# Reordered weight-split look-ahead across sweep boundaries, with semaphore waits moved to loop ends in the LoRA MLP stage

A Trainium2 kernel in raw Bass, reviewed for correctness before it was run.

## The reference

~~~python
import numpy as np
import jax
import jax.numpy as jnp
def _softmax(x, axis=-1):
    return jax.nn.softmax(x, axis=axis)
def _gelu(x):
    return jax.nn.gelu(x, approximate=True)
def _silu(x):
    return jax.nn.silu(x)
def _sigmoid(x):
    return jax.nn.sigmoid(x)
def _layernorm(x, axis=-1, eps=1e-05):
    m = jnp.mean(x, axis=axis, keepdims=True)
    v = jnp.var(x, axis=axis, keepdims=True)
    return (x - m) / jnp.sqrt(v + eps)
def _scatter_add(tgt, idx, src, axis=0):
    return tgt.at[idx].add(src)
def _segment_sum(src, seg, n):
    return jax.ops.segment_sum(src, seg, n)
kernel_name = 'mk_cond_resid_d2_seqx_r4_2b70ec'
def setup_inputs(seed: int=0):
    np.random.seed(seed)
    _w = jnp.asarray
    def _rec_inputs():
        import jax
        import jax.numpy as jnp
        _rk = jax.random.key(seed)
        x = -0.0003929 + 0.9999 * jax.random.normal(jax.random.fold_in(_rk, 1), (32, 64, 1024), jnp.float32)
        _lenS = 64 - jax.random.randint(jax.random.fold_in(_rk, 7), (32,), 0, max(1, 64 // 4) + 1, jnp.int32)
        _lenS2 = 64 - jax.random.randint(jax.random.fold_in(_rk, 8), (32,), 0, max(1, 64 // 4) + 1, jnp.int32)
        itok_B_8_3872 = jax.random.randint(jax.random.fold_in(_rk, 11), (32,), 8, 3873, jnp.int32)
        itok_B_2_6 = jax.random.randint(jax.random.fold_in(_rk, 12), (32,), 2, 7, jnp.int32)
        return (x, itok_B_8_3872, itok_B_2_6)
    x, itok_B_8_3872, itok_B_2_6 = _rec_inputs()
    def _L0_cond_setup():
        import math
        import jax, jax.numpy as jnp
        import numpy as np
        H, N, B, L = (64, 64, 16, 1024)
        DT_MIN, DT_MAX = (0.001, 0.1)
        def _get_kernel(log_dt, C, log_A_real, A_imag, length):
            Cc = C[..., 0] + 1j * C[..., 1]
            dt = jnp.exp(log_dt)
            A = -jnp.exp(log_A_real) + 1j * A_imag
            dtA = A * dt[:, None]
            P = dtA[:, :, None] * jnp.arange(length, dtype=jnp.float32)
            Cs = Cc * (jnp.exp(dtA) - 1.0) / A
            K = 2.0 * jnp.einsum('hn,hnl->hl', Cs, jnp.exp(P)).real
            return K
        key = jax.random.key(seed)
        ks = jax.random.split(key, 6)
        u = jax.random.normal(ks[0], (B, H, L), dtype=jnp.float32)
        length = jax.random.randint(ks[1], (B,), 0, L)
        log_dt = jax.random.uniform(ks[2], (H,), dtype=jnp.float32) * (math.log(DT_MAX) - math.log(DT_MIN)) + math.log(DT_MIN)
        C = jax.random.normal(ks[3], (H, N, 2), dtype=jnp.float32)
        log_A_real = jnp.log(0.5 * jnp.ones((H, N), dtype=jnp.float32))
        A_imag = math.pi * jnp.broadcast_to(jnp.arange(N, dtype=jnp.float32), (H, N))
        D = jax.random.normal(ks[4], (H,), dtype=jnp.float32)
        return {'u': u, 'length': length, 'log_dt': log_dt, 'C': C, 'log_A_real': log_A_real, 'A_imag': A_imag, 'D': D}
    _L0_cond_all = _L0_cond_setup()
    _L0_cond_in = {k: v for k, v in _L0_cond_all.items() if k in ('log_dt', 'C', 'log_A_real', 'A_imag', 'D')}
    del _L0_cond_all
    def _L1_cond_setup():
        import jax, jax.numpy as jnp
        import numpy as np
        B, N, H, F = (4, 128, 1024, 2752)
        L, R, RANK = (1, 16, 16)
        SCALE = 0.5
        key = jax.random.key(seed)
        ks = jax.random.split(key, 12)
        nrm = lambda k, shape, fan: jax.random.normal(k, shape, jnp.float32) * fan ** (-0.5)
        inp = {'x': jax.random.normal(ks[0], (B, N, H), jnp.float32), 'W_gate': nrm(ks[1], (F, H), H), 'W_up': nrm(ks[2], (F, H), H), 'W_down': nrm(ks[3], (H, F), F), 'A_gate': nrm(ks[4], (L, R, RANK, H), H), 'B_gate': nrm(ks[5], (L, R, F, RANK), RANK), 'A_up': nrm(ks[6], (L, R, RANK, H), H), 'B_up': nrm(ks[7], (L, R, F, RANK), RANK), 'A_down': nrm(ks[8], (L, R, RANK, F), F), 'B_down': nrm(ks[9], (L, R, H, RANK), RANK), 'lora_indices': jax.random.randint(ks[10], (B,), 0, R), 'layer_idx': 0}
        return inp
    _L1_cond_all = _L1_cond_setup()
    _L1_cond_in = {k: v for k, v in _L1_cond_all.items() if k in ('W_gate', 'W_up', 'W_down', 'A_gate', 'B_gate', 'A_up', 'B_up', 'A_down', 'B_down')}
    del _L1_cond_all
    return {'x': x, 'itok_B_8_3872': itok_B_8_3872, 'itok_B_2_6': itok_B_2_6, 'L0_cond_log_dt': _L0_cond_in['log_dt'], 'L0_cond_C': _L0_cond_in['C'], 'L0_cond_log_A_real': _L0_cond_in['log_A_real'], 'L0_cond_A_imag': _L0_cond_in['A_imag'], 'L0_cond_D': _L0_cond_in['D'], 'L1_cond_W_gate': _L1_cond_in['W_gate'], 'L1_cond_W_up': _L1_cond_in['W_up'], 'L1_cond_W_down': _L1_cond_in['W_down'], 'L1_cond_A_gate': _L1_cond_in['A_gate'], 'L1_cond_B_gate': _L1_cond_in['B_gate'], 'L1_cond_A_up': _L1_cond_in['A_up'], 'L1_cond_B_up': _L1_cond_in['B_up'], 'L1_cond_A_down': _L1_cond_in['A_down'], 'L1_cond_B_down': _L1_cond_in['B_down']}
def reference(x, itok_B_8_3872, itok_B_2_6, L0_cond_log_dt, L0_cond_C, L0_cond_log_A_real, L0_cond_A_imag, L0_cond_D, L1_cond_W_gate, L1_cond_W_up, L1_cond_W_down, L1_cond_A_gate, L1_cond_B_gate, L1_cond_A_up, L1_cond_B_up, L1_cond_A_down, L1_cond_B_down):
    import jax
    import jax.numpy as jnp
    def _L0_cond_ref(u, length, log_dt, C, log_A_real, A_imag, D):
        import math
        import jax, jax.numpy as jnp
        import numpy as np
        H, N, B, L = (64, 64, 16, 1024)
        DT_MIN, DT_MAX = (0.001, 0.1)
        def _get_kernel(log_dt, C, log_A_real, A_imag, length):
            Cc = C[..., 0] + 1j * C[..., 1]
            dt = jnp.exp(log_dt)
            A = -jnp.exp(log_A_real) + 1j * A_imag
            dtA = A * dt[:, None]
            P = dtA[:, :, None] * jnp.arange(length, dtype=jnp.float32)
            Cs = Cc * (jnp.exp(dtA) - 1.0) / A
            K = 2.0 * jnp.einsum('hn,hnl->hl', Cs, jnp.exp(P)).real
            return K
        Bq, Hq, Lq = u.shape
        mask = (jnp.arange(Lq) < length[:, None]).astype(u.dtype)
        u_m = u * mask[:, None, :]
        kernel = _get_kernel(log_dt, C, log_A_real, A_imag, Lq)
        n = 2 * Lq
        k_f = jnp.fft.rfft(kernel, n=n)
        u_f = jnp.fft.rfft(u_m, n=n)
        y = jnp.fft.irfft(u_f * k_f, n=n)[..., :Lq]
        y = y + u_m * D[:, None]
        return y * mask[:, None, :]
    def _L1_cond_ref(x, W_gate, W_up, W_down, A_gate, B_gate, A_up, B_up, A_down, B_down, lora_indices, layer_idx):
        import jax, jax.numpy as jnp
        import numpy as np
        B, N, H, F = (4, 128, 1024, 2752)
        L, R, RANK = (1, 16, 16)
        SCALE = 0.5
        def lora_add(base, inp, A, B):
            Ab = A[layer_idx][lora_indices]
            Bb = B[layer_idx][lora_indices]
            t = jnp.einsum('bri,bni->bnr', Ab, inp)
            return base + jnp.einsum('bor,bnr->bno', Bb, t) * SCALE
        gate = lora_add(jnp.einsum('bnh,fh->bnf', x, W_gate), x, A_gate, B_gate)
        up = lora_add(jnp.einsum('bnh,fh->bnf', x, W_up), x, A_up, B_up)
        act = jax.nn.silu(gate) * up
        down = lora_add(jnp.einsum('bnf,hf->bnh', act, W_down), act, A_down, B_down)
        return down
    x = x + _L0_cond_ref(x, itok_B_8_3872, L0_cond_log_dt, L0_cond_C, L0_cond_log_A_real, L0_cond_A_imag, L0_cond_D)
    x = x + _L1_cond_ref(x, L1_cond_W_gate, L1_cond_W_up, L1_cond_W_down, L1_cond_A_gate, L1_cond_B_gate, L1_cond_A_up, L1_cond_B_up, L1_cond_A_down, L1_cond_B_down, itok_B_2_6, 0)
    return x
_drawn_inputs = setup_inputs
def setup_inputs(seed=0):
    import zlib
    import numpy as np
    out = dict(_drawn_inputs(seed))
    spreads = {'L0_cond_log_A_real': (-0.6931471824645996, 0.2)}
    factors = {}
    for name, (base, spread) in spreads.items():
        noise = np.random.default_rng([zlib.crc32(name.encode()), seed]).standard_normal(out[name].shape)
        drawn = base * np.exp(spread * noise) if base else spread * noise
        out[name] = jnp.asarray(drawn.astype(out[name].dtype))
    for name, factor in factors.items():
        out[name] = (out[name] * factor).astype(out[name].dtype)
    return out
~~~

## The kernel before

This version passed the check below.

Parts that the change does not touch are left out, as marked.

~~~python
from contextlib import ExitStack
import numpy as np
import concourse.bass as bass
from concourse import mybir
F32 = mybir.dt.float32
F32R = mybir.dt.float32r
I32 = mybir.dt.int32
ALU = mybir.AluOpType
ACT = mybir.ActivationFunctionType
P = 128
B, H, L = 32, 64, 1024
F = 2752
R, RANK = 16, 16
C = L // P
G = 8
BG = B // G
SW = 4
T = B * H // SW
HB = H * BG
FT = F // P
FR = F - FT * P
KT = FT + 1
NS = 64
NA = 32
KPAD = P + L
HG = 8
NG = H // HG
NTT = 4
NCV = 4
GU0 = 3
TD0 = GU0 + 2 * FT
DN0 = TD0 + 3
UNITS = DN0 + 3 * C
NSLOT = 3
UW = 10
assert UNITS % NSLOT == 0 and GU0 % NSLOT == 0 and (2 * FT) % 6 == 0
GUT = C + 1
TDT = (8, 8, 6)
DNT = (8, 8, 7)
EV_TG, EV_TU, EV_L, EV_GU, EV_TD, EV_Y = 0, 1, 2, 3, 3 + FT, 5 + FT
EVS = EV_Y + C
HIS = 4 + FT
SIL = 2 + FT
GATHERS = 17
ACS = 1 + FT
CA, CB, CPOS, CMASK, CPH, CAL, CBE, CNAL = 0, 32, 64, 72, 80, 81, 82, 83
NC_ = 84
MAGIC = 12582912.0
TWO_PI = 6.283185307179586
PI_A = 6.28125
PI_B = 1014 / 2 ** 19
PI_C = TWO_PI - PI_A - PI_B
LN_A = 0.693359375
LN_B = 0.6931471805599453 - LN_A
SIN_SCALE = float(np.nextafter(np.float32(TWO_PI), np.float32(0)))
def build(nc, xt_d, xn_d, idx_d, len_d, par_d, cst_d, wgu_d, wl_d, bgu_d, wd_d, wdl_d, bd_d,
          ag_d, au_d, ad_d, out_d):
    k_d = nc.dram_tensor("k_pad", [H, KPAD], F32, kind="Internal")
    x1_d = nc.dram_tensor("x1_keep", [P, G, C, HB], F32, kind="Internal").ap()
    bgs_d = nc.dram_tensor("bgu_sel", [SW, FT + 1, P, 2 * P], F32, kind="Internal").ap()
    bds_d = nc.dram_tensor("bd_sel", [SW, C, P, 2, P], F32, kind="Internal").ap()
    ags_d = nc.dram_tensor("a_gate_sel", [SW, P, C * P], F32, kind="Internal").ap()
    aus_d = nc.dram_tensor("a_up_sel", [SW, P, C * P], F32, kind="Internal").ap()
    ads_d = nc.dram_tensor("a_down_sel", [SW, P, KT * P], F32, kind="Internal").ap()
    k_ap = k_d.ap()
    with ExitStack() as ctx:
        START = (nc.sbuf_base + 31) // 32 * 32
        ARENA = 206 * 1024
        ctx.enter_context(nc.sbuf_tensor("arena", [P, ARENA], mybir.dt.uint8))
# ... lines 70 to 77 left out
        common = Region(START)
        raw = common.take("raw", [NSLOT, UW * P])
        whi = common.take("whi", [NSLOT, UW * P], F32R)
        wlo = common.take("wlo", [NSLOT, UW * P], F32R)
        cst = common.take("cst", [NC_])
        idx = common.take("idx", [2 * B], I32)
# ... lines 84 to 93 left out
        zero = a.take("zero", [P])
        sm = {n: a.take("sm_" + n, [2 * H if n in ("z", "ek", "er", "ep", "es") else H]) for n in (
            "z", "ek", "er", "ep", "es", "dre", "dim", "r", "rc", "v", "kk", "cs", "sn", "ed", "er1", "ei",
            "nr", "ni", "u1", "u2", "u3", "u4", "ar", "den", "c1", "c2")}
# ... lines 98 to 118 left out
        ps = [ctx.enter_context(nc.psum_tensor(f"ps{i}", [P, 512], F32)) for i in range(8)]
        def sem(name):
            return ctx.enter_context(nc.semaphore(name))
# ... lines 122 to 141 left out
        s_bg = sem("s_bg")
        s_al = sem("s_al")
        s_acp = sem("s_acp")
        s_ast = sem("s_ast")
        s_raw = [sem(f"s_raw{i}") for i in range(NSLOT)]
        s_whi = sem("s_whi")
        s_wlo = sem("s_wlo")
        s_unit = sem("s_unit")
        s_ev = sem("s_ev")
        s_hi = sem("s_hi")
        s_sil = sem("s_sil")
# ... lines 153 to 157 left out
        s_xres = [sem(f"s_xres{i}") for i in range(2)]
        s_out = [sem(f"s_out{i}") for i in range(2)]
        block = ctx.enter_context(nc.Block())
        @block.sync
        def _(sp):
# ... lines 163 to 183 left out
            with sp.Fori(1, NG) as g:
                sp.wait_ge(s_kst, 16 * (g + 1))
                for i in range(HG):
                    sp.wait_ge(s_conv, HG * g + i - NTT + 1)
                    toeplitz(HG * g + i, i % NTT)
                    if i % NTT == 0:
                        sp.wait_ge(s_x1, HG * g + i - NTT)
                        residual(2 * g + i // NTT, i // NTT)
            def load(j, m, first, second, n0):
                slot = m % NSLOT
                if n0 is not None:
                    sp.wait_ge(s_wlo, n0 - NSLOT + 1)
                for dst, src in (first, second):
                    sp.dma_start(raw[:, slot, dst[0] * P:dst[1] * P], src).then_inc(s_raw[slot], 16)
            def head_units(j, n0):
                sp.wait_ge(s_bg, 16 * GATHERS * (j + 1))
                for m, src in ((0, ags_d), (1, aus_d)):
                    load(j, m, ((0, 4), src[j, :, 0:4 * P]), ((4, 8), src[j, :, 4 * P:8 * P]),
                         None if n0 is None else n0 + m)
                load(j, 2, ((0, 8), wl_d), ((8, 10), bgs_d[j, FT]), None if n0 is None else n0 + 2)
            def body_units(j):
                n0 = UNITS * j
                with sp.Fori(0, FT // 3) as t:
                    for q in range(6):
                        half = q % 2
                        load(j, GU0 + q,
                             ((0, 8), wgu_d[3 * t + q // 2, :, half * C * P:(half + 1) * C * P]),
                             ((8, 9), bgs_d[j, 3 * t + q // 2, :, half * P:(half + 1) * P]),
                             n0 + GU0 + 6 * t + q)
                k0 = 0
                for u, k in enumerate(TDT):
                    load(j, TD0 + u, ((0, 4), ads_d[j, :, k0 * P:(k0 + 4) * P]),
                         ((4, k), ads_d[j, :, (k0 + 4) * P:(k0 + k) * P]), n0 + TD0 + u)
                    k0 += k
                with sp.Fori(0, C) as c:
                    for u in range(3):
                        n = n0 + DN0 + 3 * c + u
                        if u < 2:
                            load(j, DN0 + u, ((0, 4), wd_d[c, :, u * 8 * P:(u * 8 + 4) * P]),
                                 ((4, 8), wd_d[c, :, (u * 8 + 4) * P:(u + 1) * 8 * P]), n)
                        else:
                            load(j, DN0 + u, ((0, 5), wd_d[c, :, 16 * P:21 * P]),
                                 ((5, 7), bds_d[j, c].rearrange("p g n -> p (g n)")), n)
            sp.wait_ge(s_ast, 16 * 3 * SW)
            head_units(0, None)
            with sp.Fori(0, SW - 1) as j:
                body_units(j)
                head_units(j + 1, UNITS * (j + 1))
            body_units(SW - 1)
        @block.gpsimd
        def _(pool):
            pool.memset(zero[:, :], 0.0).then_inc(s_zero, 1)
            pool.wait_ge(s_idx, 16)
            pool.wait_ge(s_xt, 16 * 4)
            def gather_b(j):
                pool.dma_start(bds_d[j, :, 0:FR, :, :], wdl_d).then_inc(s_bg, 16)
                for b8 in range(8):
                    r = pool.value_load(idx[0:1, bass.ds(8 * j + b8, 1)], min_val=0, max_val=R - 1)
                    pool.dma_start(bgs_d[j, :, b8 * RANK:(b8 + 1) * RANK, :], bgu_d[r]).then_inc(s_bg, 16)
                    p0 = FR + (b8 % BG) * RANK
                    pool.dma_start(bds_d[j, :, p0:p0 + RANK, b8 // BG, :], bd_d[r]).then_inc(s_bg, 16)
            gather_b(0)
            for m, (src, dst, kt) in enumerate(((ag_d, ags_d, C), (au_d, aus_d, C), (ad_d, ads_d, KT))):
                if m:
                    pool.wait_ge(s_ast, 16 * SW * m)
                pool.dma_start(a_all[:, 0:kt, :], src).then_inc(s_al, 16)
                pool.wait_ge(s_al, 16 * (m + 1))
                with pool.Fori(0, SW) as j:
                    pool.wait_ge(s_ast, 16 * (SW * m + j))
                    sel = a_sel[:, 0:kt * P].rearrange("p (k n) -> p k n", n=P)
                    for b8 in range(8):
                        r = pool.value_load(idx[0:1, bass.ds(8 * j + b8, 1)], min_val=0, max_val=R - 1)
                        pool.tensor_copy(sel[:, :, b8 * RANK:(b8 + 1) * RANK],
                                         a_all[:, 0:kt, bass.ds(r * RANK, RANK)]).then_inc(s_acp, 1)
                    pool.wait_ge(s_acp, 8 * (SW * m + j + 1))
                    pool.wait_ge(s_al, 16 * (m + 1))
                    pool.dma_start(dst[j], a_sel[:, 0:kt * P]).then_inc(s_ast, 16)
            pool.wait_ge(s_ast, 16 * 3 * SW)
            pool.wait_ge(s_x1, H)
            for j in range(SW):
                pool.dma_start(x1_d[:, 2 * j:2 * j + 2],
                               xt[:, 2 * j:2 * j + 2].rearrange("p g c h b -> p g c (h b)")).then_inc(s_x1st, 16)
            with pool.Fori(1, SW) as j:
                pool.wait_ge(s_bg, 16 * GATHERS * j)
                pool.wait_ge(s_x1st, 16 * SW)
                gather_b(j)
        @block.tensor
        def _(pe):
            def k_group(g):
                pe.wait_ge(s_tab, g + 1)
                for i in range(HG):
                    last = nc.tensor.matmul(ps[7][0:NA, i * NA:(i + 1) * NA], tb["gg"][:, i, :], tb["e2"][:, i, :],
                                            start=True, stop=True)
                last.then_inc(s_kmm, 1)
            def conv(h, slot, wait, first=False):
                pe.wait_ge(s_tt[slot], wait)
                if not first:
                    pe.wait_ge(s_cev, h - NCV + 1)
                for d in range(C):
                    mov = xt[:, :, 0:C - d, h, :].rearrange("p g c b -> p c g b")
                    last = nc.tensor.matmul(ps[slot][:, d * B:C * B], tt[:, slot, d * P:(d + 1) * P], mov,
                                            start=(d == 0), stop=(d == C - 1), skip_group_check=True)
                last.then_inc(s_conv, 1)
            k_group(0)
            k_group(1)
            pe.wait_ge(s_xt, 16 * 4)
            for h in range(NTT):
                conv(h, h, 16, first=True)
            for h in range(NTT, HG):
                conv(h, h % NTT, 32)
            k_group(2)
            with pe.Fori(1, NG - 2) as g:
                for i in range(HG):
                    conv(HG * g + i, i % NTT, 16 * (2 * g + i // NTT + 1))
                k_group(g + 2)
            for g in (NG - 2, NG - 1):
                for i in range(HG):
                    conv(HG * g + i, i % NTT, 16 * (2 * g + i // NTT + 1))
            def passes(out, slot, k, hi, lo, start, stop, rows=P):
                w_hi = whi[0:rows, slot, k * P:(k + 1) * P]
                w_lo = wlo[0:rows, slot, k * P:(k + 1) * P]
                nc.tensor.matmul(out, w_hi, hi, start=start, stop=False, skip_group_check=True)
                nc.tensor.matmul(out, w_hi, lo, start=False, stop=False, skip_group_check=True)
                return nc.tensor.matmul(out, w_lo, hi, start=False, stop=stop, skip_group_check=True)
            def x_tiles(bank, slot, stop):
                for k in range(C):
                    last = passes(ps[bank][:, :], slot, k, xhi[:, k, :], xlo[:, k, :], k == 0, stop and k == C - 1)
                return last
            def sweep(j):
                n0 = UNITS * j
                for m in range(2):
                    pe.wait_ge(s_wlo, n0 + m + 1)
                    for k in range(C):
                        if m == 0:
                            pe.wait_ge(s_xlo, C * j + k + 1)
                        last = passes(ps[m][:, :], m, k, xhi[:, k, :], xlo[:, k, :], k == 0, k == C - 1)
                    last.then_inc(s_unit, 1)
                pe.wait_ge(s_wlo, n0 + 3)
                x_tiles(2, 2, False)
                pe.wait_ge(s_t, 3 * j + 2)
                passes(ps[2][:, :], 2, 8, tghi[:, 0, :], tglo[:, 0, :], False, False)
                passes(ps[2][:, :], 2, 9, tghi[:, 1, :], tglo[:, 1, :], False, True).then_inc(s_unit, 1)
                with pe.Fori(0, FT // 3) as t:
                    for q in range(6):
                        bank, slot = (GU0 + q) % 6, q % NSLOT
                        pe.wait_ge(s_wlo, n0 + GU0 + 6 * t + q + 1)
                        if q % 2 == 0:
                            pe.wait_ge(s_ev, EVS * j + 3 * t + q // 2 + 1)
                        x_tiles(bank, slot, False)
                        passes(ps[bank][:, :], slot, C, tghi[:, q % 2, :], tglo[:, q % 2, :],
                               False, True).then_inc(s_unit, 1)
                k0 = 0
                for u, kt in enumerate(TDT):
                    pe.wait_ge(s_wlo, n0 + TD0 + u + 1)
                    pe.wait_ge(s_act, ACS * j + min(k0 + kt + 1, ACS))
                    for k in range(kt):
                        kk, rows = k0 + k, P if k0 + k < FT else FR
                        last = passes(ps[6][:, :], u, k, acthi[0:rows, kk, :], actlo[0:rows, kk, :],
                                      kk == 0, kk == FT, rows)
                    last.then_inc(s_unit, 1)
                    k0 += kt
                def output(c, bank):
                    for u, kt in enumerate(DNT):
                        pe.wait_ge(s_wlo, n0 + DN0 + 3 * c + u + 1)
                        if u == 0:
                            pe.wait_ge(s_ev, EVS * j + EV_Y + c - 1)
                        for k in range(min(kt, FT - 8 * u)):
                            last = passes(ps[bank][:, :], u, k, acthi[:, 8 * u + k, :], actlo[:, 8 * u + k, :],
                                          u + k == 0, False)
                        if u == 2:
                            pe.wait_ge(s_t, 3 * j + 3)
                            for g in range(2):
                                cols = slice(g * HB, (g + 1) * HB)
                                last = passes(ps[bank][:, cols], u, 5 + g, acthi[:, FT, cols], actlo[:, FT, cols],
                                              False, True)
                        last.then_inc(s_unit, 1)
                with pe.Fori(0, C // 2) as c2:
                    output(2 * c2, 7)
                    output(2 * c2 + 1, 6)
            with pe.Fori(0, SW) as j:
                sweep(j)
        @block.scalar
        def _(act):
            act.wait_ge(s_small, 1)
            nc.scalar.activation(sm["sn"][:, :], sm["r"][:, :], ACT.Sin, scale=SIN_SCALE).then_inc(s_smallA, 1)
            nc.scalar.activation(sm["cs"][:, :], sm["rc"][:, :], ACT.Sin, scale=SIN_SCALE).then_inc(s_smallA, 1)
            def tables(g):
                act.wait_ge(s_arg, g + 1)
                nc.scalar.activation(tb["m1"][:], tb["q1"][:], ACT.Exp).then_inc(s_trig, 1)
                nc.scalar.activation(tb["m2"][:], tb["q2"][:], ACT.Exp).then_inc(s_trig, 1)
                nc.scalar.activation(tb["s1"][:], tb["f"][:], ACT.Sin, scale=SIN_SCALE).then_inc(s_trig, 1)
                nc.scalar.activation(tb["co1"][:], tb["fc"][:], ACT.Sin, scale=SIN_SCALE).then_inc(s_trig, 1)
                nc.scalar.activation(tb["s2"][:], tb["f3"][:], ACT.Sin, scale=SIN_SCALE).then_inc(s_trig, 1)
                act.wait_ge(s_ksb, g + 1)
                dst = k_ap[bass.ds(HG * g, HG), P:KPAD].rearrange("h (a b) -> a h b", b=NA)
                act.dma_start(dst, ksb[0:NA, :, :]).then_inc(s_kst, 16)
                act.wait_ge(s_kst, 16 * (g + 1))
            with act.Fori(0, NG) as g:
                tables(g)
            def split_hi(unit, m, cols, first=False):
                loads, n = unit
                slot = m % NSLOT
                act.wait_ge(s_raw[slot], loads)
                if not first:
                    act.wait_ge(s_unit, n - NSLOT + 1)
                nc.scalar.activation(whi[:, slot, 0:cols * P], raw[:, slot, 0:cols * P], ACT.Copy).then_inc(s_whi, 1)
            def unit(j, m, t=0):
                return (UNITS // NSLOT * 32 * j + 32 * (m // NSLOT + 1) + 64 * t, UNITS * j + m + 6 * t)
            def t_hi(j, e):
                act.wait_ge(s_ev, EVS * j + e + 1)
                nc.scalar.activation(tghi[:, e, :], atmp[:, e, :], ACT.Copy).then_inc(s_hi, 1)
            def act_hi(j, ev, k, slot, rows=P):
                act.wait_ge(s_ev, ev + 1)
                nc.scalar.activation(acthi[0:rows, bass.ds(k, 1), :].rearrange("p a n -> p (a n)"),
                                     atmp[0:rows, slot, :], ACT.Copy).then_inc(s_hi, 1)
            def x_hi(c, src):
                nc.scalar.activation(xhi[:, c, :], src, ACT.Copy).then_inc(s_xhi, 1)
            def x1_chunk(j, c):
                return x1_d[:, bass.ds(2 * j, 2), c, :]
            def by_group(tile):
                return tile.rearrange("p (g n) -> p g n", g=2)
            def residual_in(j, c):
                act.wait_ge(s_ev, EVS * j + (EV_Y + c - 1 if c >= 2 else 0))
                act.dma_start(by_group(xres[:, c % 2, :]), x1_chunk(j, c)).then_inc(s_xres[c % 2], 16)
            def next_x_in(j, c):
                act.wait_ge(s_xlo, C * (j + 1) + max(c - 1, 0))
                act.dma_start(by_group(xstage[:, c % 2, :]), x1_chunk(j + 1, c)).then_inc(s_xst[c % 2], 16)
            def store(j, c):
                act.wait_ge(s_ev, EVS * j + EV_Y + c + 1)
                act.dma_start(out_d[:, bass.ds(2 * j, 2), c, :],
                              by_group(ostage[:, c % 2, :])).then_inc(s_out[c % 2], 16)
            def steps_gu(j, t, look):
                for q in range(6):
                    m = GU0 + 1 + q
                    look(m + 2, t)
                    act.wait_ge(s_unit, UNITS * j + m + 6 * t)
                    i3, bank = q // 2, (GU0 + q) % 6
                    if q % 2 == 0:
                        nc.scalar.activation(sg[:, i3, :], ps[bank][:, :], ACT.Silu).then_inc(s_sil, 1)
                    else:
                        act_hi(j, EVS * j + EV_GU + 3 * t + i3, 3 * t + i3, i3)
            def sweep(j, last):
                def look(m, t=0):
                    if m < UNITS:
                        cols = (GUT if m < TD0 else TDT[m - TD0] if m < DN0 else DNT[(m - DN0) % 3])
                        cols = UW if m == 2 else C if m < 2 else cols
                        split_hi(unit(j, m, t), m, cols)
                    elif not last:
                        split_hi(unit(j + 1, m - UNITS), m, C)
                look(2)
                act.wait_ge(s_unit, UNITS * j + 1)
                look(3)
                t_hi(j, 0)
                look(4)
                t_hi(j, 1)
                look(5)
                act.wait_ge(s_unit, UNITS * j + 3)
                nc.scalar.activation(sg[0:FR, 2, :], ps[2][0:FR, :], ACT.Silu).then_inc(s_sil, 1)
                nc.scalar.activation(upc[0:FR, :], ps[2][FR:P, :], ACT.Copy).then_inc(s_sil, 1)
                act.wait_ge(s_x1st, 16 * SW)
                act_hi(j, EVS * j + EV_L, FT, 2, FR)
                with act.Fori(0, FT // 3 - 1) as t:
                    steps_gu(j, t, look)
                steps_gu(j, FT // 3 - 1, lambda m, t: look(m + 6 * t))
                for m in (46, 47, 48):
                    look(m + 2)
                act.wait_ge(s_ev, EVS * j + EV_TD + 2)
                nc.scalar.activation(acthi[FR:P, FT, :], atmp[FR:P, 0, :], ACT.Copy).then_inc(s_hi, 1)
                for c in range(2):
                    residual_in(j, c)
                    if not last:
                        next_x_in(j, c)
                for c in range(C):
                    look(DN0 + 3 * c + 3)
                    if c:
                        store(j, c - 1)
                    if c and c + 1 < C:
                        residual_in(j, c + 1)
                        if not last:
                            next_x_in(j, c + 1)
                    if not last:
                        act.wait_ge(s_xst[c % 2], 16 * (C // 2) * j + 16 * (c // 2 + 1))
                        x_hi(c, xstage[:, c % 2, :])
                    for m in range(DN0 + 3 * c + 4, min(DN0 + 3 * c + 6, UNITS + 2)):
                        look(m)
                store(j, C - 1)
            act.wait_ge(s_x1, H)
            act.wait_ge(s_ast, 16 * 3 * SW)
            for c in range(C):
                x_hi(c, xt[:, 0:2, c, :, :].rearrange("p g h b -> p g (h b)"))
                if c < 2:
                    split_hi(unit(0, c), c, C, first=True)
            with act.Fori(0, SW - 1) as j:
                sweep(j, False)
            sweep(SW - 1, True)
            for i in range(2):
                act.wait_ge(s_out[i], 16 * SW * C // 2)
        @block.vector
        def _(dve):
            V = nc.vector
            count = [0]
            def link(ins):
                count[0] += 1
                ins.then_inc(s_chain, 1)
                dve.wait_ge(s_chain, count[0])
            dve.wait_ge(s_in, 16 * 3)
            def exp(dst, z, n):
                k, r, p, s = (sm[x][:, 0:n] for x in ("ek", "er", "ep", "es"))
                link(V.tensor_scalar(p, z, 88.0, -87.0, ALU.min, ALU.max))
                link(V.tensor_scalar(k, p, 1.4426950408889634, MAGIC, ALU.mult, ALU.add))
                link(V.tensor_scalar(k, k, MAGIC, None, ALU.subtract))
                link(V.scalar_tensor_tensor(r, k, -LN_A, p, ALU.mult, ALU.add))
                link(V.scalar_tensor_tensor(r, k, -LN_B, r, ALU.mult, ALU.add))
                link(V.tensor_scalar(p, r, 1.0 / 5040, 1.0 / 720, ALU.mult, ALU.add))
                for f in (120, 24, 6, 2, 1):
                    link(V.tensor_tensor(p, p, r, ALU.mult))
                    link(V.tensor_scalar(p, p, 1.0 / f, None, ALU.add))
                link(V.tensor_tensor(p, p, r, ALU.mult))
                link(V.tensor_scalar(p, p, 1.0, None, ALU.add))
                link(V.tensor_scalar(s, k, 127.0, None, ALU.add))
                link(V.tensor_copy(eki[:, 0:n], s))
                link(V.tensor_scalar(eki[:, 0:n], eki[:, 0:n], 23, None, ALU.logical_shift_left))
                link(V.tensor_tensor(dst, p, eki[:, 0:n].bitcast(F32), ALU.mult))
            dt, are = sm["z"][:, 0:H], sm["z"][:, H:2 * H]
            exp(sm["z"][:, :], par[:, 0:2, :].rearrange("p a h -> p (a h)"), 2 * H)
            link(V.tensor_scalar(sm["ar"][:], are, -1.0, None, ALU.mult))
            link(V.tensor_tensor(sm["dre"][:], sm["ar"][:], dt, ALU.mult))
            link(V.tensor_tensor(sm["dim"][:], par[:, 2, :], dt, ALU.mult))
            kk, v, r, rc = (sm[x][:] for x in ("kk", "v", "r", "rc"))
            link(V.tensor_scalar(kk, sm["dim"][:], 1.0 / TWO_PI, MAGIC, ALU.mult, ALU.add))
            link(V.tensor_scalar(kk, kk, MAGIC, None, ALU.subtract))
            link(V.scalar_tensor_tensor(v, kk, -PI_A, sm["dim"][:], ALU.mult, ALU.add))
            link(V.scalar_tensor_tensor(v, kk, -PI_B, v, ALU.mult, ALU.add))
            link(V.scalar_tensor_tensor(v, kk, -PI_C, v, ALU.mult, ALU.add))
            link(V.tensor_scalar(v, v, 1.0 / TWO_PI, None, ALU.mult))
            link(V.tensor_scalar(kk, v, MAGIC, MAGIC, ALU.add, ALU.subtract))
# ... lines 520 to 558 left out
            STEPS = 18
# ... lines 560 to 605 left out
            k_out(0, False)
            tables(1, True)
            k_out(1, True)
            dve.wait_ge(s_xt, 16 * 4)
            with dve.Fori(0, NG - 2) as g:
                for i in range(NTT):
                    evacuate(HG * g + i, i, 0, 16 * (g + 1))
                tables(g + 2, True)
                for i in range(NTT, HG):
                    evacuate(HG * g + i, i % NTT, 1, 16 * (g + 1))
                k_out(g + 2, True)
            with dve.Fori(NG - 2, NG) as g:
                for i in range(HG):
                    evacuate(HG * g + i, i % NTT, i // NTT, 16 * (g + 1))
            def split_lo(n, m, cols):
                slot = m % NSLOT
                dve.wait_ge(s_whi, n + 1)
                V.tensor_tensor(wlo[:, slot, 0:cols * P], raw[:, slot, 0:cols * P],
                                whi[:, slot, 0:cols * P].bitcast(F32), ALU.subtract).then_inc(s_wlo, 1)
            def x_lo(n, c, src):
                dve.wait_ge(s_xhi, n)
                V.tensor_tensor(xlo[:, c, :], src, xhi[:, c, :].bitcast(F32), ALU.subtract).then_inc(s_xlo, 1)
            lmask = cst[:, CMASK:CMASK + 8].rearrange("p (g b) -> p g b", g=2)
            def evac_t(j, m):
                dve.wait_ge(s_unit, UNITS * j + m + 1)
                for g in range(2):
                    cols = slice(g * HB, (g + 1) * HB)
                    ins = V.tensor_tensor(atmp[:, m, cols].rearrange("p (h b) -> p h b", b=BG),
                                          ps[m][:, cols].rearrange("p (h b) -> p h b", b=BG),
                                          lmask[:, g:g + 1, :].broadcast_to([P, H, BG]), ALU.mult)
                ins.then_inc(s_ev, 1)
                dve.wait_ge(s_hi, HIS * j + m + 1)
                V.tensor_tensor(tglo[:, m, :], atmp[:, m, :], tghi[:, m, :].bitcast(F32),
                                ALU.subtract).then_inc(s_t, 1)
            def act_lo(hi_count, k, slot, rows=P):
                dve.wait_ge(s_hi, hi_count)
                one = bass.ds(k, 1)
                V.tensor_tensor(actlo[0:rows, one, :].rearrange("p a n -> p (a n)"), atmp[0:rows, slot, :],
                                acthi[0:rows, one, :].rearrange("p a n -> p (a n)").bitcast(F32),
                                ALU.subtract).then_inc(s_act, 1)
            def steps_gu(j, t, look):
                for q in range(6):
                    m = GU0 + 1 + q
                    look(m + 2, t)
                    if q % 2:
                        i3, bank = q // 2, (GU0 + q) % 6
                        dve.wait_ge(s_unit, UNITS * j + m + 6 * t)
                        dve.wait_ge(s_sil, SIL * j + 2 + 3 * t + i3 + 1)
                        V.tensor_tensor(atmp[:, i3, :], sg[:, i3, :], ps[bank][:, :], ALU.mult).then_inc(s_ev, 1)
                        act_lo(HIS * j + 3 + 3 * t + i3 + 1, 3 * t + i3, i3)
            def sweep(j, last):
                def look(m, t=0):
                    if m < UNITS:
                        cols = (GUT if m < TD0 else TDT[m - TD0] if m < DN0 else DNT[(m - DN0) % 3])
                        cols = UW if m == 2 else C if m < 2 else cols
                        split_lo(UNITS * j + m + 6 * t, m, cols)
                    elif not last:
                        split_lo(UNITS * j + m, m, C)
                look(2)
                look(3)
                evac_t(j, 0)
                look(4)
                evac_t(j, 1)
                look(5)
                dve.wait_ge(s_sil, SIL * j + 2)
                V.tensor_tensor(atmp[0:FR, 2, :], sg[0:FR, 2, :], upc[0:FR, :], ALU.mult).then_inc(s_ev, 1)
                act_lo(HIS * j + 3, FT, 2, FR)
                with dve.Fori(0, FT // 3 - 1) as t:
                    steps_gu(j, t, look)
                steps_gu(j, FT // 3 - 1, lambda m, t: look(m + 6 * t))
                for m in (46, 47, 48):
                    look(m + 2)
                dve.wait_ge(s_unit, UNITS * j + DN0)
                for g in range(2):
                    rows, cols = slice(g * FR, (g + 1) * FR), slice(g * HB, (g + 1) * HB)
                    V.tensor_tensor(atmp[FR:P, 0, cols].rearrange("p (h b) -> p h b", b=BG),
                                    ps[6][rows, cols].rearrange("p (h b) -> p h b", b=BG),
                                    lmask[rows, g:g + 1, :].broadcast_to([FR, H, BG]), ALU.mult).then_inc(s_ev, 1)
                dve.wait_ge(s_hi, HIS * j + HIS)
                V.tensor_tensor(actlo[FR:P, FT, :], atmp[FR:P, 0, :], acthi[FR:P, FT, :].bitcast(F32),
                                ALU.subtract).then_inc(s_t, 1)
                for c in range(C):
                    if not last:
                        x_lo(C * (j + 1) + c + 1, c, xstage[:, c % 2, :])
                    for m in range(DN0 + 3 * c + 1, DN0 + 3 * c + 4):
                        if m + 2 < UNITS + 2:
                            look(m + 2)
                    dve.wait_ge(s_unit, UNITS * j + DN0 + 3 * c + 3)
                    dve.wait_ge(s_xres[c % 2], 16 * (C // 2) * j + 16 * (c // 2 + 1))
                    dve.wait_ge(s_out[c % 2], 16 * (C // 2) * j + 16 * (c // 2))
                    V.tensor_tensor(ostage[:, c % 2, :], ps[7 - c % 2][:, :], xres[:, c % 2, :],
                                    ALU.add).then_inc(s_ev, 1)
            dve.wait_ge(s_x1, H)
            for c in range(C):
                x_lo(c + 1, c, xt[:, 0:2, c, :, :].rearrange("p g h b -> p g (h b)"))
                if c < 2:
                    split_lo(c, c, C)
            with dve.Fori(0, SW - 1) as j:
                sweep(j, False)
            sweep(SW - 1, True)
def constants():
    p = np.arange(P)
    cst = np.zeros((P, NC_), np.float32)
    cst[:, CA:CA + NA] = NA * np.arange(NA)
    cst[:, CB:CB + NA] = np.arange(NA)
    cst[:, CPOS:CPOS + C] = P * np.arange(C)[None, :] + p[:, None]
    cst[:, CMASK:CMASK + 8] = 0.5 * (p[:, None] // RANK == np.arange(8)[None, :])
    cst[:, CPH] = np.where(p < NS, 0.25, 0.0)
    cst[:, CAL] = np.where(p < NS, 2.0, 0.0)
    cst[:, CBE] = np.where(p < NS, 0.0, -2.0)
    cst[:, CNAL] = -cst[:, CAL]
    return cst
def layouts(x, itok_B_8_3872, itok_B_2_6, L0_cond_log_dt, L0_cond_C, L0_cond_log_A_real, L0_cond_A_imag,
            L0_cond_D, L1_cond_W_gate, L1_cond_W_up, L1_cond_W_down, L1_cond_A_gate, L1_cond_B_gate,
            L1_cond_A_up, L1_cond_B_up, L1_cond_A_down, L1_cond_B_down):
    c = np.ascontiguousarray
    a = {}
    xs = np.asarray(x).reshape(G, BG, H, C, P).transpose(4, 0, 3, 2, 1)
    a["xt"] = c(xs[::-1])
    a["xn"] = c(xs.transpose(3, 0, 2, 1, 4).reshape(H // NTT, NTT, P, C * B).transpose(0, 2, 1, 3))
    a["idx"] = c(np.asarray(itok_B_2_6).reshape(1, B))
    a["len"] = c(np.asarray(itok_B_8_3872).reshape(1, B))
    rows = lambda v: np.broadcast_to(np.asarray(v)[None, :], (P, H))
    twice = lambda m: np.concatenate([np.asarray(m).T, np.asarray(m).T], 0)
    Cc = np.asarray(L0_cond_C)
    a["par"] = c(np.stack([rows(L0_cond_log_dt), twice(L0_cond_log_A_real), twice(L0_cond_A_imag),
                           twice(Cc[..., 0]), twice(Cc[..., 1]), rows(L0_cond_D)], 1))
    a["cst"] = constants()
    FW = FT * P
    tiles = lambda w: np.asarray(w)[:FW].reshape(FT, P, C, P).transpose(0, 3, 2, 1).reshape(FT, P, C * P)
    wg, wu = np.asarray(L1_cond_W_gate), np.asarray(L1_cond_W_up)
    a["wgu"] = c(np.concatenate([tiles(wg), tiles(wu)], 2))
    rest = lambda w: w[FW:].reshape(FR, C, P).transpose(2, 1, 0)
    a["wl"] = c(np.concatenate([rest(wg), rest(wu)], 2).reshape(P, C * P))
    bg, bu = (np.asarray(v)[0].transpose(0, 2, 1) for v in (L1_cond_B_gate, L1_cond_B_up))
    bgu = np.zeros((R, FT + 1, RANK, 2 * P), np.float32)
    for n, v in enumerate((bg, bu)):
        bgu[:, :FT, :, n * P:(n + 1) * P] = v[:, :, :FW].reshape(R, RANK, FT, P).transpose(0, 2, 1, 3)
    bgu[:, FT, :, 0:FR] = bg[:, :, FW:]
    bgu[:, FT, :, P + FR:2 * P] = bu[:, :, FW:]
    a["bgu"] = bgu
# ... lines 747 to 760 left out
ORDER = ("xt", "xn", "idx", "len", "par", "cst", "wgu", "wl", "bgu", "wd", "wdl", "bd", "ag", "au", "ad")
def program(arrays):
    import concourse.bacc as bacc
    nc = bacc.Bacc("TRN2", target_bir_lowering=False, num_devices=1)
    args = [nc.dram_tensor(n, arrays[n].shape, mybir.dt.from_np(arrays[n].dtype), kind="ExternalInput").ap()
            for n in ORDER]
    out = nc.dram_tensor("out", (P, G, C, HB), F32, kind="ExternalOutput").ap()
# ... lines 768 to 777 left out
~~~

## The change

The change makes each sweep begin with all three weight slots already split, so unit 2 is rounded and differenced with units 0 and 1 in the previous sweep (or the prologue) rather than at the start of its own. It also rearranges the waits that guard buffer reuse. The pool's selection loop waits for its own store at the end of each trip, the vector engine waits for all output stores at the end of a sweep, and waits that are trivially met on the first trips go away. Arithmetic, layouts and DMA contents are meant to stay the same.

~~~diff
--- before.py
+++ after.py
@@ -248,17 +248,18 @@
                     pool.wait_ge(s_ast, 16 * SW * m)
                 pool.dma_start(a_all[:, 0:kt, :], src).then_inc(s_al, 16)
                 pool.wait_ge(s_al, 16 * (m + 1))
                 with pool.Fori(0, SW) as j:
-                    pool.wait_ge(s_ast, 16 * (SW * m + j))
                     sel = a_sel[:, 0:kt * P].rearrange("p (k n) -> p k n", n=P)
                     for b8 in range(8):
                         r = pool.value_load(idx[0:1, bass.ds(8 * j + b8, 1)], min_val=0, max_val=R - 1)
                         pool.tensor_copy(sel[:, :, b8 * RANK:(b8 + 1) * RANK],
                                          a_all[:, 0:kt, bass.ds(r * RANK, RANK)]).then_inc(s_acp, 1)
                     pool.wait_ge(s_acp, 8 * (SW * m + j + 1))
                     pool.wait_ge(s_al, 16 * (m + 1))
                     pool.dma_start(dst[j], a_sel[:, 0:kt * P]).then_inc(s_ast, 16)
+                    pool.wait_ge(s_ast, 16 * (SW * m + j + 1))
+                    pool.wait_ge(s_al, 16 * (m + 1))
             pool.wait_ge(s_ast, 16 * 3 * SW)
             pool.wait_ge(s_x1, H)
             for j in range(SW):
                 pool.dma_start(x1_d[:, 2 * j:2 * j + 2],
@@ -402,9 +403,10 @@
                 return x1_d[:, bass.ds(2 * j, 2), c, :]
             def by_group(tile):
                 return tile.rearrange("p (g n) -> p g n", g=2)
             def residual_in(j, c):
-                act.wait_ge(s_ev, EVS * j + (EV_Y + c - 1 if c >= 2 else 0))
+                if c >= 2:
+                    act.wait_ge(s_ev, EVS * j + EV_Y + c - 1)
                 act.dma_start(by_group(xres[:, c % 2, :]), x1_chunk(j, c)).then_inc(s_xres[c % 2], 16)
             def next_x_in(j, c):
                 act.wait_ge(s_xlo, C * (j + 1) + max(c - 1, 0))
                 act.dma_start(by_group(xstage[:, c % 2, :]), x1_chunk(j + 1, c)).then_inc(s_xst[c % 2], 16)
@@ -425,13 +427,11 @@
             def sweep(j, last):
                 def look(m, t=0):
                     if m < UNITS:
                         cols = (GUT if m < TD0 else TDT[m - TD0] if m < DN0 else DNT[(m - DN0) % 3])
-                        cols = UW if m == 2 else C if m < 2 else cols
                         split_hi(unit(j, m, t), m, cols)
                     elif not last:
-                        split_hi(unit(j + 1, m - UNITS), m, C)
-                look(2)
+                        split_hi(unit(j + 1, m - UNITS), m, C if m < UNITS + 2 else UW)
                 act.wait_ge(s_unit, UNITS * j + 1)
                 look(3)
                 t_hi(j, 0)
                 look(4)
@@ -463,17 +463,18 @@
                             next_x_in(j, c + 1)
                     if not last:
                         act.wait_ge(s_xst[c % 2], 16 * (C // 2) * j + 16 * (c // 2 + 1))
                         x_hi(c, xstage[:, c % 2, :])
-                    for m in range(DN0 + 3 * c + 4, min(DN0 + 3 * c + 6, UNITS + 2)):
+                    for m in range(DN0 + 3 * c + 4, DN0 + 3 * c + 6):
                         look(m)
+                look(UNITS + 2)
                 store(j, C - 1)
             act.wait_ge(s_x1, H)
             act.wait_ge(s_ast, 16 * 3 * SW)
             for c in range(C):
                 x_hi(c, xt[:, 0:2, c, :, :].rearrange("p g h b -> p g (h b)"))
-                if c < 2:
-                    split_hi(unit(0, c), c, C, first=True)
+                if c < NSLOT:
+                    split_hi(unit(0, c), c, C if c < 2 else UW, first=True)
             with act.Fori(0, SW - 1) as j:
                 sweep(j, False)
             sweep(SW - 1, True)
             for i in range(2):
@@ -656,13 +657,11 @@
             def sweep(j, last):
                 def look(m, t=0):
                     if m < UNITS:
                         cols = (GUT if m < TD0 else TDT[m - TD0] if m < DN0 else DNT[(m - DN0) % 3])
-                        cols = UW if m == 2 else C if m < 2 else cols
                         split_lo(UNITS * j + m + 6 * t, m, cols)
                     elif not last:
-                        split_lo(UNITS * j + m, m, C)
-                look(2)
+                        split_lo(UNITS * j + m, m, C if m < UNITS + 2 else UW)
                 look(3)
                 evac_t(j, 0)
                 look(4)
                 evac_t(j, 1)
@@ -686,21 +685,26 @@
                                 ALU.subtract).then_inc(s_t, 1)
                 for c in range(C):
                     if not last:
                         x_lo(C * (j + 1) + c + 1, c, xstage[:, c % 2, :])
-                    for m in range(DN0 + 3 * c + 1, DN0 + 3 * c + 4):
-                        if m + 2 < UNITS + 2:
-                            look(m + 2)
+                    for m in range(DN0 + 3 * c + 3, DN0 + 3 * c + 6):
+                        look(m)
+                    if c == C - 1:
+                        look(UNITS + 2)
                     dve.wait_ge(s_unit, UNITS * j + DN0 + 3 * c + 3)
                     dve.wait_ge(s_xres[c % 2], 16 * (C // 2) * j + 16 * (c // 2 + 1))
-                    dve.wait_ge(s_out[c % 2], 16 * (C // 2) * j + 16 * (c // 2))
+                    if c >= 2:
+                        dve.wait_ge(s_out[c % 2], 16 * (C // 2) * j + 16 * (c // 2))
                     V.tensor_tensor(ostage[:, c % 2, :], ps[7 - c % 2][:, :], xres[:, c % 2, :],
                                     ALU.add).then_inc(s_ev, 1)
+                if not last:
+                    for i in range(2):
+                        dve.wait_ge(s_out[i], 16 * (C // 2) * (j + 1))
             dve.wait_ge(s_x1, H)
             for c in range(C):
                 x_lo(c + 1, c, xt[:, 0:2, c, :, :].rearrange("p g h b -> p g (h b)"))
-                if c < 2:
-                    split_lo(c, c, C)
+                if c < NSLOT:
+                    split_lo(c, c, C if c < 2 else UW)
             with dve.Fori(0, SW - 1) as j:
                 sweep(j, False)
             sweep(SW - 1, True)
 def constants():
~~~

## The check

The check is the build for the chip, then a run in the instruction-level simulator with its race detector on. The run must end, and the outputs must be finite and agree with the reference within bounds. The ways it can end:

A. it passes
B. a data race: two accesses to the same memory (SBUF, PSUM or DRAM) that nothing orders, a PSUM bank conflict among them
C. a semaphore race: a wait that different increments can meet, or an increment or clear that is not ordered with a wait and can change what the wait sees
D. deadlock or hang: instructions wait on each other for ever, whether the build finds the cycle, the simulator stops, or the run times out
E. NaN or inf turns up in an output or on the way
F. wrong values: finite, but they differ from the reference by more than the check allows
G. a read of memory that was never written or still holds another tile's data, or an access out of bounds
H. the build refuses the kernel: no space, an operand or instruction that the hardware rules do not allow, or a check of the builder such as low-precision accumulation
I. the chip stops the program with an error

## The review, before the run

Constants: `FT`=21, `TD0`=45, `DN0`=48, `UNITS`=72, `EVS`=34, `NSLOT`=3.

**Checked and found safe**
- Pool selection loop: the wait `16 * (SW * m + j + 1)` after the store orders the DMA read of `a_sel` before the next trip's `tensor_copy`. It matches one increment of 16 per trip.
- `residual_in` for c<2: `act.wait_ge(s_ev, EVS * j + EV_TD + 2)` runs just before it on the same queue. It implies that the previous sweep's 34 events are done, so `xres` is free.
- `ostage`: for c>=2 the wait is 64j+16·(c//2). For c<2 the new end-of-sweep wait `16 * (C // 2) * (j + 1)` covers reuse, and `store(j, 7)` does not depend on it.
- Prologue: units 0, 1 and 2 are split once each, with widths 8, 8 and 10. The load of unit 2 needs `s_bg` of gather 0 and SP's earlier wait on `s_ast`. `s_whi` and `s_wlo` both reach 3.
- Early split of the next unit 2: it needs `s_unit` ≥ 72(j+1), so PE must finish unit 71. PE's `output(7)` needs Y events only through c=5, so there is no cycle.
- Shapes, dtypes, PSUM banks, SBUF space and numerics are untouched.

**Least trusted place: the look-ahead at c = C-1**

Units looked at in a sweep must be 3..71, then 72, 73 and 74 for the next sweep, each once.
- The start and gate/up part covers 3..47, and `for m in (46, 47, 48)` covers 48..50.
- On ScalarE, `look(DN0 + 3 * c + 3)` plus `range(DN0 + 3 * c + 4, DN0 + 3 * c + 6)` gives 51+3c, 52+3c and 53+3c. At c=7 these are 72, 73 and 74. The old bound `min(..., UNITS + 2)` cut off 74, and that bound is gone.
- `look(UNITS + 2)` then follows, which is 74 again.
- On VectorE, `range(DN0 + 3 * c + 3, DN0 + 3 * c + 6)` at c=7 also gives 72, 73 and 74. `if c == C - 1: look(UNITS + 2)` then repeats 74.

In the last sweep m>=72 does nothing. In the three `Fori` sweeps both engines split unit 74 twice.

At the end of sweep 0, `s_whi` should be 3+69+3 = 75, but it becomes 76, and `s_wlo` does the same. The second `split_hi` waits for the same `s_raw[2]` count and the same `s_unit` ≥ 72, both already met. ScalarE therefore rewrites `whi[:, 2, 0:1280]` at once.

VectorE's first `split_lo` starts at `s_whi` ≥ 75, which the first copy supplies, and it reads the same `whi` slot. No wait orders that read against ScalarE's second write. The Trainium skill's architecture overview says engines run in parallel and synchronise only through semaphores, so this is an unordered read and write.

More follows from the same repeat:
- VectorE's second `split_lo` also waits only for 75, so the second `whi` write does not gate it.
- The load of unit 77 into raw slot 2 waits for `s_wlo` ≥ 75, which the first `split_lo` meets. The DMA may then overwrite `raw` while both repeated splits still read it.
- In sweep 1, unit 75's `split_lo` waits for `s_whi` ≥ 76, which the repeated increment already supplies. It may read `whi` slot 0 before ScalarE writes it, and PE's `s_wlo` waits are one too low as well.

The surplus increments release waits early, so they do not hang. Each of these semaphores has one producing engine in program order, so a semaphore race is a less natural report than a data race. Without a detector the result would be wrong weight residues.

The earliest conflict is on `whi` slot 2 at the end of sweep 0. Everything before it is ordered as in the passing version.

A 3%, B 87%, C 4%, D 2%, E 0.5%, F 2%, G 0.5%, H 0.5%, I 0.5%.

Forecast: B

## The result

The version failed with a data race.

~~~text
RaceCondition: Single-core race (core 0)
WRITE(whi_50) without proper synchronization with prior op WRITE(whi_50) which is Activation instruction #212, but this WRITE is only synchronized with Activation instructions through #207.
Prior Instruction I-3383 : ACT Activation wait:S[s_unit]>=R[Activation_tmp_3364] out=[dt.float32r@whi_50_set+2560:[[3840, 128], [1, 1280]]] in=[dt.float32@raw_49_set+2560:[[3840, 128], [1, 1280]], 0, 1, 0] func=ActivationFunctionType.Copy  update:S[s_whi]++1
Current Instruction I-3386 : ACT Activation wait:S[s_unit]>=R[Activation_tmp_3364] out=[dt.float32r@whi_50_set+2560:[[3840, 128], [1, 1280]]] in=[dt.float32@raw_49_set+2560:[[3840, 128], [1, 1280]], 0, 1, 0] func=ActivationFunctionType.Copy  update:S[s_whi]++1
~~~

## The repair

A later version passed the same check. Against the failing version:

~~~diff
--- before.py
+++ after.py
@@ -460,19 +460,18 @@
                     if c and c + 1 < C:
                         residual_in(j, c + 1)
                         if not last:
                             next_x_in(j, c + 1)
                     if not last:
                         act.wait_ge(s_xst[c % 2], 16 * (C // 2) * j + 16 * (c // 2 + 1))
                         x_hi(c, xstage[:, c % 2, :])
                     for m in range(DN0 + 3 * c + 4, DN0 + 3 * c + 6):
                         look(m)
-                look(UNITS + 2)
                 store(j, C - 1)
             act.wait_ge(s_x1, H)
             act.wait_ge(s_ast, 16 * 3 * SW)
             for c in range(C):
                 x_hi(c, xt[:, 0:2, c, :, :].rearrange("p g h b -> p g (h b)"))
                 if c < NSLOT:
                     split_hi(unit(0, c), c, C if c < 2 else UW, first=True)
             with act.Fori(0, SW - 1) as j:
                 sweep(j, False)
@@ -682,20 +681,18 @@
                                     lmask[rows, g:g + 1, :].broadcast_to([FR, H, BG]), ALU.mult).then_inc(s_ev, 1)
                 dve.wait_ge(s_hi, HIS * j + HIS)
                 V.tensor_tensor(actlo[FR:P, FT, :], atmp[FR:P, 0, :], acthi[FR:P, FT, :].bitcast(F32),
                                 ALU.subtract).then_inc(s_t, 1)
                 for c in range(C):
                     if not last:
                         x_lo(C * (j + 1) + c + 1, c, xstage[:, c % 2, :])
                     for m in range(DN0 + 3 * c + 3, DN0 + 3 * c + 6):
                         look(m)
-                    if c == C - 1:
-                        look(UNITS + 2)
                     dve.wait_ge(s_unit, UNITS * j + DN0 + 3 * c + 3)
                     dve.wait_ge(s_xres[c % 2], 16 * (C // 2) * j + 16 * (c // 2 + 1))
                     if c >= 2:
                         dve.wait_ge(s_out[c % 2], 16 * (C // 2) * j + 16 * (c // 2))
                     V.tensor_tensor(ostage[:, c % 2, :], ps[7 - c % 2][:, :], xres[:, c % 2, :],
                                     ALU.add).then_inc(s_ev, 1)
                 if not last:
                     for i in range(2):
                         dve.wait_ge(s_out[i], 16 * (C // 2) * (j + 1))
~~~

## Which parts matter

Each of these was run through the same check:

- only the part of the repair at lines 469 to 469 (from `look(UNITS + 2)`) of the failing version: failed with a data race ("RaceCondition: Single-core race (core 0) / WRITE(wlo_51) without proper synchronization with prior op WRITE(wlo_51) which is DVE instruction #539, but this WRITE is only synchronized with DVE instructions through #535. / Prior Instruction I-4671 : DVE TensorTensor wait:S[s_whi]>=R[DVE_tmp_4668] out=[dt.float32r@wlo_51_set+2560:[[3840, 128], [1, 1280]]] in=[dt.float32@raw_49_set+2560:[[3840, 128], [1, 1280]], dt.float32@whi_50_set+2560:[[3840, 128], [1, 1280]]] op=AluOpType.subtract  update:S[s_wlo]++1")
- only the part of the repair at lines 691 to 692 (from `if c == C - 1:`) of the failing version: failed with a data race, as before

## Why

**The repeated unit.** Each sweep should look ahead over units 3 to 71 and then over units 0, 1 and 2 of the next sweep, which it calls 72, 73 and 74. In ScalarE's loop over `c`, `look(DN0 + 3 * c + 3)` and `for m in range(DN0 + 3 * c + 4, DN0 + 3 * c + 6):` give 51+3c, 52+3c and 53+3c. At c=7 these are 72, 73 and 74. The old cap `min(DN0 + 3 * c + 6, UNITS + 2)` left 74 out, and the change removed that cap.

The change also added `look(UNITS + 2)` after the loop, so unit 74 is split again. VectorE does the same: `range(DN0 + 3 * c + 3, DN0 + 3 * c + 6)` already ends at 74, and `if c == C - 1:` repeats it. In the last sweep both calls do nothing, so the fault lies in the three `Fori` trips.

**From the repeat to the message.** `split_hi` guards a slot with `act.wait_ge(s_unit, n - NSLOT + 1)`. For n=74 that is `s_unit` >= 72, meaning that PE has finished unit 71, the previous owner of slot 2. For the second split of 74 the previous owner is the first split of 74, which that wait does not cover. Nothing else that ScalarE waits on between the two splits covers it either.

The message shows exactly this. Both instructions wait on the same register `R[Activation_tmp_3364]`. Both write `whi_50_set+2560`, which is slot 2 (2 × 1280), over 1280 columns, the `UW` width of a unit 2.

**The numbers.** Take ScalarE's activations and DMA starts, counted from 1, up to the first split of 74 in sweep 0:
- 42 activations and 8 DMAs for the small tables and the eight groups;
- 11 activations in the prologue;
- 96 activations in the sweep before the `c` loop;
- 32 activations in the `c` loop;
- 23 DMAs in the sweep: 8 `residual_in`, 8 `next_x_in` and 7 stores.

The total is 212, the tool's prior instruction. Counting back, 208 to 211 are the split of 72, `store(j, 6)`, `x_hi` and the split of 73. So 207 is the split of unit 71. That is as far as `s_unit` >= 72 reaches, through PE's wait on `s_wlo` for unit 71 and VectorE's wait on `s_whi`. The counting rule is inferred from this fit.

**The repair.** It deletes the extra `look(UNITS + 2)` on ScalarE and the `if c == C - 1:` pair on VectorE. The runs of parts show that both are needed:
- With only the ScalarE line removed, the same write-write race appears on `wlo` at the same offset and width. The second `split_lo` also waits for `s_whi` >= 75, which is already met.
- With only the VectorE lines removed, it fails with a data race as before.

This is a cure and does not just silence the check. Each unit is now split once per sweep, and after sweep 0 `s_whi` and `s_wlo` stand at 3 + 69 + 3 = 75, which the later waits on these two semaphores assume. The pool waits, the condition in `residual_in`, the `s_out` waits and the `NSLOT` prologue stay in the passing version and have no part in the fault.

**Not settled.** The check stopped at the first race. No run shows whether the surplus counts would also have been reported, or whether the outputs would have been wrong.

## On a chip

It could do harm on a chip. The two reported writes normally store the same values in a strict FIFO queue (the Trainium skill's PSUM page), but the surplus counts let unit 75's `split_lo` in sweep 1 pass `s_whi` >= 76 before ScalarE has written that slot, and let PE's `s_wlo` waits pass one unit early, which can give wrong residues. This rests on the kernel's code and that page; nothing was run on a chip.

## The review in hindsight

The review was right. The deciding step was enumerating the units at the last trip: "At c=7 these are 72, 73 and 74", followed by "`look(UNITS + 2)` then follows, which is 74 again". It also found the same repeat on VectorE and that both calls do nothing in the last sweep, and it worked out 76 against 75.

There is one real flaw. It rightly placed the earliest conflict on `whi` slot 2, but the only pair it named there was VectorE's read against ScalarE's second write. The tool reported the two ScalarE writes against each other. The step "ScalarE therefore rewrites `whi[:, 2, 0:1280]` at once" stops short of asking what orders that write after the first one. The guard `act.wait_ge(s_unit, n - NSLOT + 1)` with n=74 reaches only unit 71, so the detector counts the two writes as unordered even on one engine. The slot, the sweep end and the letter are unaffected.

## What to carry to other kernels

When a change moves a look-ahead step across a loop boundary, list the indices that each engine handles on the last trip and check that each unit appears exactly once. A removed cap and an added call may both supply the same unit. A slot guard computed from the unit number protects against the previous owner of the slot and does not protect a unit against itself. The race detector reported two unsynchronised writes from one engine, so program order on a queue did not satisfy it, and a repeat mirrored on two engines had to be removed from both.
